# A change to a kernel

A Trainium2 kernel in raw Bass. Each change is traced through the code before it is run; then its result is given, and at the end why.

## The inputs

From the reference program:

~~~python
kernel_name = 'mk_vit_tower_d1_tok_img768_r4_e944db'
~~~

The reference program's inputs, by name, type and shape:

~~~text
x: float32 [64, 4, 96, 96]
L0_tok_ln1_g: float32 [4096]
L0_tok_ln1_b: float32 [4096]
L0_tok_W_proj: float32 [4096, 192]
L0_tok_b_proj: float32 [192]
L0_tok_ln2_g: float32 [192]
L0_tok_ln2_b: float32 [192]
L0_attn_theta: float32 [96]
L0_attn_W_combine: float32 [192, 96]
L0_ffn_router_w: float32 [8, 192]
L0_ffn_Wg: float32 [8, 768, 192]
L0_ffn_Wu: float32 [8, 768, 192]
L0_ffn_Wd: float32 [8, 192, 768]
~~~

## The kernel

This version passes the check below. Parts that the changes do not touch are left out, as marked.

~~~python
import math
from contextlib import ExitStack
import concourse.bass as bass
from concourse import mybir
def vit_tower(nc, x, ln1_g, ln1_b, w_proj, b_proj, ln2_g, ln2_b, theta, w_comb, router,
              w_exp, out, slot_x, pair_y):
    f32 = mybir.dt.float32
    f16 = mybir.dt.float16
    bf16 = mybir.dt.bfloat16
    i32 = mybir.dt.int32
    u32 = mybir.dt.uint32
    ALU = mybir.AluOpType
    ACT = mybir.ActivationFunctionType
    AX = mybir.AxisListType.X
    TILES, P, KT, TOKX = x.shape
    TOK = TOKX - 1
    ONE_Q = TOK // 32 * 32
    D = w_proj.shape[1]
    D2 = D - P
    KD = KT * P
    SEQ = 9
    IMGS = TOK // SEQ
    NTOK = out.shape[0]
    LAST = NTOK - (TILES - 1) * TOK
    Q = theta.shape[0]
    HEADS = 12
    DK = Q // HEADS
    HB = 4
    HA = HEADS // HB
    DX = DK + 1
    E, _, EW = w_exp.shape
    HID = 768
    W2 = 2 * HID
    BLK = 256
    STEPS = HID // BLK
    HT = BLK // P
    CHUNK = P
    CHUNKS = (2 * NTOK + E * (CHUNK - 1)) // CHUNK
    FIRST = 4
    ROW = D + (P - D2) + 1
    NP = 8
    PW = EW // NP
    STAGES = 6
    GROUPS = [(0, 2), (2, 4), (4, 5)]
    EPS = 1e-5
    BIG = 512.0
    MAGIC = 1.5 * 2.0 ** 23
    TWO_PI_A = 6.28125
    TWO_PI_B = 2 * math.pi - TWO_PI_A
    RSQRT_SEED = float(0x5F3759DF)
    EARLY = 4
    EARLY_VEC = 8
    def on_pool(n):
        return n >= EARLY_VEC
    def splits(n):
        return sum(on_pool(i) == on_pool(n) for i in range(n + 1))
    def spread(ap, dim, n):
        shape = list(ap.shape)
        shape[dim] = n
        return ap.broadcast_to(shape)
    ctx = ExitStack()
    with ctx:
        def sb(name, shape, dt=f32):
            return ctx.enter_context(nc.sbuf_tensor(name, shape, dt))
        def sem(name):
            return ctx.enter_context(nc.semaphore(name))
        experts = sb("experts", [P, E * EW])
        flat = experts[:, :]
        hi_w = flat.bitcast(f16)
        lo_w = flat.bitcast(bf16)
        at = EARLY * EW
        gw = flat[:, at:at + KT * (D + 1)].rearrange("p (k d) -> p k d", k=KT)
        at += KT * (D + 1)
        xbuf = flat[:, at:at + 2 * KT * TOKX].rearrange("p (b k t) -> p b k t", b=2, k=KT)
        at += 2 * KT * TOKX
        GS = 4
        NG = KT // GS
        sq = flat[:, at:at + 2 * GS * TOK].rearrange("p (b k t) -> p b k t", b=2, k=GS)
        at += 2 * GS * TOK
        ssq = flat[:, at:at + 2 * GS * TOK].rearrange("p (b k t) -> p b k t", b=2, k=GS)
        at += 2 * GS * TOK
        def carve(size, dt=f32):
            nonlocal at
            at += size
            assert at <= E * EW
            return flat[:, at - size:at].bitcast(dt)
        diff = carve(P, i32)
        part = carve(TOK, i32)
        imgd = carve(TOK, i32).rearrange("p (i r) -> p i r", i=IMGS)
# ... lines 90 to 96 left out
        wraw = flat[:, 2 * EW:2 * EW + KT * D].rearrange("p (k d) -> p k d", k=KT)
        stage = sb("stage", [P, STAGES, PW])
        gcol = sb("gcol", [P, KT])
        bcol = sb("bcol", [P, KT])
# ... lines 101 to 104 left out
        before = sb("before", [P, P], bf16)
# ... lines 106 to 134 left out
        QAB = TILES * 2 * HEADS * 4 * DK // 2
        PRB = HB * HA * TOK
        ANG = 3 * 3 * Q
# ... lines 138 to 144 left out
        TP = TOK + 1
# ... lines 146 to 172 left out
        def reuse_shared(words, dt=f32):
            nonlocal at2
            at2 += words
            assert at2 <= QAB + PRB + ANG
            return shared[:, at2 - words:at2].bitcast(dt)
        xc = reuse_shared(4 * ROW).rearrange("p (j w) -> p j w", j=4)
        x1h = reuse_shared(2 * CHUNK, f16).rearrange("p (j k t) -> p j k t", j=2, k=2)
# ... lines 180 to 188 left out
        PARTS = 2 * D
        late = yy.rearrange("p a t d -> p (a t d)").bitcast(f16)
        parts = late[:, 0:TILES * PARTS].rearrange("p (t c) -> p t c", t=TILES)
        picks = late[:, TILES * PARTS:TILES * (PARTS + 3 * CHUNK)].rearrange("p (b t c) -> p b t c", b=3, t=TILES)
        got = yy
        BANK = 512
        ps = ctx.enter_context(nc.psum_tensor("ps", [P, 8 * BANK], f32))
        def pcol(b, off, n, rows=P):
            return ps[0:rows, b * BANK + off:b * BANK + off + n]
        Y_BANKS = (3, 6)
        ps_qT = pcol(7, 0, BANK).bitcast(f16)
        def emb_at(t):
            return t * 256
        def ssq_at(t):
            return (7 * BANK + 400 if t < 2 else t // 2 * BANK + 500) + t
        def in_group(g, off, n, rows):
            return ps[0:rows, g * BANK + off:g * BANK + off + n]
        LOGITS = BANK - 2 * E
        w_in = [sem(f"w_in{j}") for j in range(4)]
# ... lines 208 to 211 left out
        consts_in = sem("consts_in")
        stage_in = [sem(f"stage_in{j}") for j in range(STAGES)]
        hi_done = sem("hi_done")
        split_vec = sem("split_vec")
        split_pool = sem("split_pool")
        blank_out = sem("blank_out")
        pool_consts = sem("pool_consts")
# ... lines 219 to 275 left out
        N_CONSTS = 7 * 16
        KC = KT // 4
        def wait_x(eng, t, j):
            if t == 0:
                eng.wait_ge(x0_in[j], 16)
            else:
                eng.wait_ge(x_in[t % 2], 16 * ((t + 1) // 2))
        def take_rest(eng, ops, n):
            e, j = divmod(n, NP)
            to = 2 * e * EW + j * PW
            eng.wait_ge(hi_done, n + 1)
            ops.tensor_tensor(lo_w[:, to + EW:to + EW + PW], stage[:, n % STAGES, :], hi_w[:, to:to + PW],
                              ALU.subtract).then_inc(split_pool if on_pool(n) else split_vec, 1)
        block = ctx.enter_context(nc.Block())
        @block.sync
        def _(sp):
            def load_x(t):
                if t >= 2:
                    sp.wait_ge(tok_done, t - 1)
                    sp.wait_ge(sq_ready, NG * (t - 1))
                sp.dma_start(xbuf[:, t % 2], x[t]).then_inc(x_in[t % 2], 16)
            def load_piece(n):
                e, j = divmod(n, NP)
                k = n % STAGES
                if n >= STAGES:
                    sp.wait_ge(split_pool if on_pool(n - STAGES) else split_vec, splits(n - STAGES))
                sp.dma_start(stage[:, k, :], w_exp[e, :, j * PW:(j + 1) * PW]).then_inc(stage_in[k], 16)
            sp.dma_start(gcol[:, :], ln1_g).then_inc(gain_in, 16)
            wsrc = w_proj.rearrange("(p k) d -> p k d", p=P)
            for j in range(4):
                ks = slice(j * KC, (j + 1) * KC)
                sp.dma_start(wraw[:, ks, :], wsrc[:, ks, :]).then_inc(w_in[j], 16)
                sp.dma_start(xbuf[:, 0, ks, :], x[0, :, ks, :]).then_inc(x0_in[j], 16)
            sp.dma_start(bcol[:, :], ln1_b).then_inc(bias_in, 16)
            load_x(1)
            for dst, src in ((theta_b, theta), (ln2g_b, ln2_g), (ln2b_b, ln2_b), (bproj_b, b_proj)):
                sp.dma_start(dst[:, :], spread(src.rearrange("(o n) -> o n", o=1), 0, P)).then_inc(consts_in, 16)
            sp.dma_start(wcomb[:, :], w_comb).then_inc(consts_in, 16)
            sp.dma_start(rt1[:, :], router[0:P, :]).then_inc(consts_in, 16)
            sp.dma_start(rt2[:, :], router[P:D, :]).then_inc(consts_in, 16)
            for n in range(0, STAGES):
                load_piece(n)
            load_x(2)
            for n in range(STAGES, 9):
                load_piece(n)
            load_x(3)
            for n in range(9, 14):
                load_piece(n)
            load_x(4)
            sp.wait_ge(pool_consts, 1)
            slots = slot_x.rearrange("(c p) w -> p c w", p=CHUNK)
            sp.dma_start(slots[:, :, 0:ROW - 1], spread(blank[:, :].rearrange("p (o w) -> p o w", o=1), 1, CHUNKS)).then_inc(blank_out, 16)
            sp.dma_start(slots[:, :, ROW - 1:ROW].bitcast(i32), spare_pair[:, :].rearrange("p (c o) -> p c o", o=1),
                         allow_slow_non_contiguous=True).then_inc(blank_out, 16)
            for n in range(14, NP * E):
                load_piece(n)
            sp.wait_ge(scattered, 16 * 2 * TILES)
            def load_chunk(c, j, reuse):
                if reuse:
                    sp.wait_ge(y_out[j % 2], 8 * (c - j) + (16 * (j // 2) - 16))
                sp.dma_start(xc[:, j, :], slot_x[bass.ts(c, CHUNK), :]).then_inc(xc_in[j], 16)
            for j in range(4):
                load_chunk(j, j, False)
            with sp.Fori(1, CHUNKS // 4) as i:
                for j in range(4):
                    load_chunk(4 * i + j, j, True)
            for k in range(2):
                sp.wait_ge(y_out[k], 16 * (CHUNKS // 2))
            for a, n, rows in ((0, TILES - 1, TOK), (TILES - 1, 1, LAST)):
                for k in range(2):
                    r0 = k * NTOK + a * TOK
                    sp.dma_start(got[0:rows, k, a:a + n, :],
                                 pair_y[r0:r0 + n * rows, :].rearrange("(t p) d -> p t d", p=rows)).then_inc(got_in, 16)
            sp.wait_ge(res_ready, TILES)
            for a, n, rows in ((0, TILES - 1, TOK), (TILES - 1, 1, LAST)):
                sp.dma_start(out[a * TOK:a * TOK + n * rows, :].rearrange("(t p) d -> p t d", p=rows),
                             h0[0:rows, a:a + n, :]).then_inc(out_done, 16)
            sp.wait_ge(out_done, 32)
        @block.gpsimd
        def _(pool):
            steps = [0]
            def link(ins):
                steps[0] += 1
                ins.then_inc(pchain, 1)
                pool.wait_ge(pchain, steps[0])
            g = nc.gpsimd
            g.memset(ones[:, :], 1.0)
            g.memset(halfpi[:, :], math.pi / 2)
            g.memset(blank[:, :], 0.0)
            g.memset(ones_b[:, :], 1.0)
            g.memset(qx[:, :, :, :], 1.0)
            for c in range(CHUNKS // 2):
                g.memset(pow8[:, :, c:c + 1], 8.0 ** c)
            link(g.iota(diff[:, :], pattern=[[-1, P]], base=0, channel_multiplier=1))
            for b in range(HB):
                r = slice(32 * b, 32 * b + 32)
                link(g.iota(part[r, :], pattern=[[0, TOK]], base=0, channel_multiplier=1))
                link(g.iota(imgd[r, :, :], pattern=[[1, IMGS], [0, SEQ]], base=0, channel_multiplier=-1))
            g.iota(e_iota_i[:, :], pattern=[[1, E]], base=0, channel_multiplier=0)
            g.iota(c_iota_i[:, :, :], pattern=[[1, CHUNKS], [0, E]], base=0, channel_multiplier=0)
            g.iota(m_iota_i[:, :, :], pattern=[[0, E], [CHUNK, TILES]], base=0, channel_multiplier=0)
            for t in range(TILES):
                for k in range(2):
                    g.iota(xs[:, t, k, ROW - 1:ROW].bitcast(i32), pattern=[[0, 1]], base=k * NTOK + t * TOK, channel_multiplier=1)
            g.iota(validi[:, :], pattern=[[TOK, TILES]], base=0, channel_multiplier=1)
            g.iota(spare_pair[:, :], pattern=[[CHUNK, CHUNKS]], base=2 * NTOK, channel_multiplier=1).then_inc(pool_consts, 1)
            for t in range(TILES):
                acc = ssq[:, t % 2]
                for j in range(1, NG):
                    n = NG * t + j
                    pool.wait_ge(sq_ready, n + 1)
                    added = (NG - 1) * t + j
                    g.tensor_tensor(acc, acc, sq[:, added % 2], ALU.add).then_inc(sq_used, 1)
                    pool.wait_ge(sq_used, added)
                g.tensor_tensor(acc[:, 0:2], acc[:, 0:2], acc[:, 2:4], ALU.add).then_inc(ssq_ready, 1)
            for n in range(NP * E):
                if on_pool(n):
                    take_rest(pool, g, n)
            pool.wait_ge(blank_out, 32)
            pool.wait_ge(xs_ready, len(GROUPS))
            pool.wait_ge(pos_ready, 1)
            for t in range(TILES):
                rows = TOK if t < TILES - 1 else LAST
                for k in range(2):
                    pool.indirect_dma_start(
                        out=slot_x, out_offset=bass.IndirectOffsetOnAxis(ap=posi[0:rows, k, t:t + 1], axis=0),
                        in_=xs[0:rows, t, k, :], in_offset=None).then_inc(scattered, 16)
            for c in range(CHUNKS):
                pool.wait_ge(xc_in[c % 4], 16 * (c // 4 + 1))
                pool.wait_ge(y_ready, c + 1)
                pool.indirect_dma_start(
                    out=pair_y, out_offset=bass.IndirectOffsetOnAxis(ap=xc[:, c % 4, ROW - 1:ROW].bitcast(u32), axis=0),
                    in_=yc[:, c % 2, :], in_offset=None).then_inc(y_out[c % 2], 16)
        @block.scalar
        def _(sc):
            a = nc.scalar
            def squares(t, j0, j1):
                for j in range(j0, j1):
                    n = NG * t + j
                    wait_x(sc, t, j * GS // KC)
                    if j == 0 and t >= 2:
                        sc.wait_ge(ssq_done, t - 1)
                    if j > 0 and (NG - 1) * t + j > 2:
                        sc.wait_ge(sq_used, (NG - 1) * t + j - 2)
                    dst = ssq[:, t % 2] if j == 0 else sq[:, ((NG - 1) * t + j) % 2]
                    a.activation(dst, xbuf[:, t % 2, j * GS:(j + 1) * GS, 0:TOK], ACT.Square).then_inc(sq_ready, 1)
            def high_part(n):
                e, j = divmod(n, NP)
                to = 2 * e * EW + j * PW
                if n == NP * 2:
                    sc.wait_ge(csum_ready, 1)
                if n == NP * EARLY:
                    sc.wait_ge(tok_done, TILES)
                    sc.wait_ge(ssq_done, TILES)
                    sc.wait_ge(blank_out, 32)
                sc.wait_ge(stage_in[n % STAGES], 16 * (n // STAGES + 1))
                a.copy(hi_w[:, to:to + PW], stage[:, n % STAGES, :]).then_inc(hi_done, 1)
            def cosine(n, dst, src):
                sc.wait_ge(abs_ready, n + 1)
                a.activation(dst, src, ACT.Sin, bias=halfpi[0:TOK, 0:1], scale=-1.0).then_inc(cos_ready, 1)
            def turned(t):
                sc.wait_ge(qT_done, t + 1)
                a.copy(qabT[:, :, 0:TOK], ps_qT[:, 0:2 * HA * TP].rearrange("p (g t) -> p g t", t=TP)[:, :, 0:TOK]).then_inc(qT_ready, 1)
            def attend(t):
                sc.wait_ge(scores_done, t + 1)
                if t >= 1:
                    sc.wait_ge(pv_done, t)
                a.activation(probs[0:TOK].rearrange("p b a t -> p b (a t)"),
                             ps[0:TOK, 3 * BANK:7 * BANK].rearrange("p (b n) -> p b n", b=HB)[:, :, 0:HA * TOK],
                             ACT.Exp, scale=DK ** -0.5).then_inc(probs_ready, 1)
            def outputs(g):
                t0, t1 = GROUPS[g]
                n = t1 - t0
                sc.wait_ge(oT_done, g + 1)
                if g:
                    sc.wait_ge(proj_done, g)
                a.copy(oT[:, 0:n, :], in_group(g, 0, n * TOK, Q).rearrange("p (t c) -> p t c", t=n)).then_inc(oT_ready, 1)
            def rows(g):
                t0, t1 = GROUPS[g]
                n = t1 - t0
                sc.wait_ge(xn_ready, g + 1)
                sc.wait_ge(xnT_done, g + 1)
                if g:
                    sc.wait_ge(logits_done, g)
                a.copy(xnT[:, 0, 0:n, :], in_group(g, 0, n * TOK, P).rearrange("p (t c) -> p t c", t=n))
                a.copy(xnT[0:D2, 1, 0:n, :], in_group(g, 2 * TOK, n * TOK, D2).rearrange("p (t c) -> p t c", t=n)).then_inc(xnT_ready, 1)
                a.copy(parts[0:TOK, t0:t1, 0:D], xs[0:TOK, t0:t1, 0, 0:D]).then_inc(parts_high, 1)
                for k in range(2):
                    if k:
                        a.copy(xs[0:TOK, t0:t1, k, 0:D], xs[0:TOK, t0:t1, 0, 0:D])
                    last = a.copy(xs[0:TOK, t0:t1, k, D:ROW - 1], xs[0:TOK, t0:t1, 0, P:D])
                last.then_inc(xs_ready, 1)
            def high_parts(n0, n1):
                for n in range(n0, n1):
                    high_part(n)
            sc.wait_ge(pool_consts, 1)
            squares(0, 0, NG)
            squares(1, 0, NG // 2)
            for j in range(4):
                squares(1, 4 + j, 5 + j)
                high_part(j)
            for j in range(NG):
                squares(2, j, j + 1)
                if j == 2:
                    sc.wait_ge(tok_done, 2)
                    a.copy(c1_row, ps[ONE_Q:TOKX, emb_at(0):emb_at(0) + D]).then_inc(c1_ready, 1)
                if j in (0, 1, 5, 6, 7):
                    high_part(4 + j - (3 if j > 1 else 0))
            cosine(0, ctheta[0:TOK, :], ang[0:TOK, 0, 0, :])
            for j in range(NG):
                squares(3, j, j + 1)
                if j > 2:
                    high_part(6 + j)
            cosine(1, ang[0:TOK, 1, 0:2], ang[0:TOK, 0, 0:2])
            squares(4, 0, 3)
            turned(0)
            squares(4, 3, 5)
            attend(0)
            turned(1)
            squares(4, 5, NG)
            attend(1)
            high_parts(14, 20)
            cosine(2, ang[0:TOK, 1, 0:2], ang[0:TOK, 0, 0:2])
            high_parts(20, 24)
            turned(2)
            high_part(24)
            attend(2)
            turned(3)
            high_parts(25, 31)
            cosine(3, ang[0:TOK, 1, 0:1], ang[0:TOK, 0, 0:1])
            attend(3)
            high_parts(31, 37)
            turned(4)
            outputs(0)
            attend(4)
            high_parts(37, 42)
            outputs(1)
            rows(0)
            outputs(2)
            rows(1)
            high_parts(42, 46)
            rows(2)
            high_parts(46, 50)
            sc.wait_ge(gap_ready, 1)
            a.activation(gexp[:, :], gap[:, :], ACT.Exp).then_inc(gexp_ready, 1)
            high_parts(50, NP * E)
            def silu(n, s):
                sc.wait_ge(gu_done, n + 1)
                if not (isinstance(n, int) and n < 2):
                    sc.wait_ge(hid_ready, n - 1)
                a.activation(act[:, s % 2, :], pcol(s % 3, 0, BLK), ACT.Silu).then_inc(act_ready, 1)
            def hidden_high(n, s):
                sc.wait_ge(hidT_done, n + 1)
                a.copy(hh[:, s % 2], pcol(4 + s % 2, 0, BLK).rearrange("p (h t) -> p h t", h=HT)).then_inc(hh_ready, 1)
            def rows_picked(c):
                sc.wait_ge(xcT_done, c + 1)
                a.copy(x1h[:, c % 2], pcol(7, 0, 2 * CHUNK).rearrange("p (k t) -> p k t", k=2)).then_inc(xh_ready, 1)
                a.copy(x1l[:, c % 2, :], pcol(7, 2 * CHUNK, CHUNK)).then_inc(xcT_ready, 1)
            def rows_high(c, j):
                if isinstance(c, int) and c < FIRST:
                    return rows_picked(c)
                sc.wait_ge(xcT_done, c + 1)
                a.copy(x1h[:, j % 2], pcol(7, 0, 2 * CHUNK).rearrange("p (k t) -> p k t", k=2)).then_inc(xh_ready, 1)
            def round4(first, last, c0, n0):
                for s in range(4 * STEPS):
                    j, r = divmod(s, STEPS)
                    silu(n0 + s, s)
                    if not (first and s == 0):
                        hidden_high(n0 + (s - 1), s - 1)
                    if r == 1 and not (last and j == 3):
                        rows_high(c0 + (j + 1), j + 1)
            rows_high(0, 0)
            round4(True, False, 0, 0)
            with sc.Fori(1, CHUNKS // 4 - 1) as i:
                round4(False, False, 4 * i, i * (4 * STEPS))
            round4(False, True, CHUNKS - 4, (CHUNKS - 4) * STEPS)
            hidden_high(CHUNKS * STEPS - 1, CHUNKS * STEPS - 1)
        @block.vector
        def _(dve):
            v = nc.vector
            steps = [0]
            def link(ins):
                steps[0] += 1
                ins.then_inc(vchain, 1)
                dve.wait_ge(vchain, steps[0])
            def rests(n0, n1):
                for n in range(n0, n1):
                    if not on_pool(n):
                        take_rest(dve, v, n)
            def rsqrt(var, t0, t1):
                vv, y, w = (rs[0:TOK, i, t0:t1] for i in (1, 0, 2))
                link(v.tensor_scalar(vv, var, 1.0, EPS, ALU.mult, ALU.add))
                link(v.tensor_scalar(rsi[0:TOK, t0:t1], vv.bitcast(i32), -0.5, RSQRT_SEED, ALU.mult, ALU.add))
                at = rsi[0:TOK, t0:t1].bitcast(f32)
                for _ in range(3):
                    link(v.scalar_tensor_tensor(w, at, -0.5, at, ALU.mult, ALU.mult))
                    link(v.tensor_tensor(w, w, vv, ALU.mult))
                    link(v.scalar_tensor_tensor(y, w, 1.5, at, ALU.add, ALU.mult))
                    at = y
            def normalize(dst, src, t0, t1):
                for t in range(t0, t1):
                    last = v.bn_stats(bns[0:TOK, t, :], src(t))
                link(last)
                for t in range(t0, t1):
                    last = v.bn_aggr(mv[0:TOK, t, :], bns[0:TOK, t, :])
                link(last)
                rsqrt(mv[0:TOK, t0:t1, 1], t0, t1)
                for t in range(t0, t1):
                    d = dst(t)
                    last = v.tensor_scalar(d, src(t)[:, 0:d.shape[1]], mv[0:TOK, t, 0:1], rs[0:TOK, 0, t:t + 1], ALU.subtract, ALU.mult)
                return last
            def reduce_angle(src, dst):
                link(v.tensor_scalar(dst(0), src, 1 / (2 * math.pi), MAGIC, ALU.mult, ALU.add))
                v.tensor_scalar(dst(1), dst(0), MAGIC, -TWO_PI_A, ALU.subtract, ALU.mult)
                link(v.tensor_scalar(dst(2), dst(0), MAGIC, -TWO_PI_B, ALU.subtract, ALU.mult))
                link(v.tensor_tensor(dst(0), dst(1), src, ALU.add))
                link(v.tensor_tensor(dst(1), dst(0), dst(2), ALU.add))
                v.scalar_tensor_tensor(dst(0), dst(1), -1.0, dst(1), ALU.mult, ALU.max).then_inc(abs_ready, 1)
            dve.wait_ge(gain_in, 16)
            v.memset(gw[:, :, D:D + 1], 1.0)
            for j in range(4):
                dve.wait_ge(w_in[j], 16)
                ks = slice(j * KC, (j + 1) * KC)
                v.tensor_tensor(gw[:, ks, 0:D], wraw[:, ks, :], spread(gcol[:, ks].rearrange("p (k o) -> p k o", o=1), 2, D),
                                ALU.mult).then_inc(gw_ready, 1)
            dve.wait_ge(pool_consts, 1)
            v.tensor_scalar(ident[:, :], diff[:, :], 0.0, None, ALU.is_equal)
            v.tensor_scalar(ident_h[:, :], diff[:, :], 0.0, None, ALU.is_equal)
            v.tensor_scalar(before[:, :], diff[:, :], 0.0, None, ALU.is_lt)
            img = imgd[:, :, :].rearrange("p i r -> p (i r)")
            v.tensor_scalar(mask_f[:, 0, :], img, 0.0, None, ALU.is_equal)
            link(v.tensor_scalar(mask_f[:, 1, :], img, 0.0, BIG, ALU.is_equal, ALU.mult))
            v.scalar_tensor_tensor(mask[:, 0, :], part[:, :], float(IMGS), mask_f[:, 0, :], ALU.is_equal, ALU.add)
            link(v.tensor_scalar(mask_f[:, 2, :], part[:, :], float(IMGS), -BIG, ALU.is_equal, ALU.mult))
            v.tensor_tensor(mask[:, 1, :], mask_f[:, 2, :], mask_f[:, 1, :], ALU.add)
            link(v.tensor_copy(own[:, :], validi[:, 0:1]))
            v.tensor_scalar(slot_iota[:, :], diff[:, :], -1.0, own[:, :], ALU.mult, ALU.add)
            v.tensor_copy(e_iota[:, :], e_iota_i[:, :])
            v.tensor_copy(c_iota[:, :, :], c_iota_i[:, :, :])
            v.tensor_copy(m_iota[:, :, :], m_iota_i[:, :, :])
            v.tensor_scalar(pick_one, part[ONE_Q:TOKX, :], float(TOK - ONE_Q), None, ALU.is_equal)
            v.memset(either[:, TILES, :], 0.0)
            v.memset(topf[:, :, :], 0.0)
            v.memset(top[:, :, :], 0.0)
            v.tensor_scalar(valid[:, :], validi[:, :], float(NTOK), None, ALU.is_lt).then_inc(vec_consts, 1)
            dve.wait_ge(vec_consts, 1)
            dve.wait_ge(bias_in, 16)
            link(v.tensor_tensor(wraw, wraw, spread(bcol[:, :].rearrange("p (k o) -> p k o", o=1), 2, D), ALU.mult))
            v.tensor_reduce(csum, wraw.rearrange("p k d -> p d k"), AX, ALU.add).then_inc(csum_ready, 1)
            dve.wait_ge(consts_in, N_CONSTS)
            reduce_angle(theta_b[0:TOK, :], lambda i: ang[0:TOK, i, 0, :])
            rests(0, EARLY_VEC)
            dve.wait_ge(c_bcast, 1)
            v.tensor_copy(c1[0:TOK, :], pcol(6, 0, D, TOK))
            link(v.tensor_tensor(c2[:, :], pcol(6, D, D), bproj_b[:, :], ALU.add))
            def front(g):
                t0, t1 = GROUPS[g]
                n = t1 - t0
                dve.wait_ge(tok_done, t1)
                dve.wait_ge(ssq_done, t1)
                nm, msq, var = (small[0:TOK, i, t0:t1] for i in range(3))
                emb = ps[0:TOK, emb_at(t0):emb_at(t0) + n * 256].rearrange("p (t c) -> p t c", c=256)
                link(v.tensor_scalar(nm, emb[:, :, D], -1.0 / KD, None, ALU.mult))
                link(v.tensor_tensor(msq, nm, nm, ALU.mult))
                link(v.scalar_tensor_tensor(var, ps[0:TOK, ssq_at(t0):ssq_at(t0) + n], 1.0 / KD, msq, ALU.mult, ALU.subtract))
                rsqrt(var, t0, t1)
                for t in range(t0, t1):
                    last = v.scalar_tensor_tensor(y0[0:TOK, t, :], c1[0:TOK, :], small[0:TOK, 0, t:t + 1], emb[:, t - t0, 0:D], ALU.mult, ALU.add)
                link(last)
                for t in range(t0, t1):
                    last = v.scalar_tensor_tensor(y1[0:TOK, t, :], y0[0:TOK, t, :], rs[0:TOK, 0, t:t + 1], c2[0:TOK, :], ALU.mult, ALU.add)
                link(last)
                link(normalize(lambda t: y0[0:TOK, t, :], lambda t: y1[0:TOK, t, :], t0, t1))
                row = lambda w: spread(w[0:TOK, :].rearrange("p (o d) -> p o d", o=1), 1, n)
                link(v.tensor_tensor(y1[0:TOK, t0:t1, :], y0[0:TOK, t0:t1, :], row(ln2g_b), ALU.mult))
                link(v.tensor_tensor(h0[0:TOK, t0:t1, :], y1[0:TOK, t0:t1, :], row(ln2b_b), ALU.add))
                link(normalize(lambda t: y0[0:TOK, t, 0:Q], lambda t: h0[0:TOK, t, :], t0, t1))
                dve.wait_ge(cos_ready, g + 1)
                reduce_angle(y0[0:TOK, t0:t1, 0:Q], lambda i: ang[0:TOK, i, 0:n, :])
                dve.wait_ge(cos_ready, g + 2)
                qg = qx[0:TOK, t0:t1, :, 0:DK]
                v.tensor_tensor(qg, ang[0:TOK, 1, 0:n, :].rearrange("p t (h d) -> p t h d", d=DK),
                                spread(ctheta[0:TOK, :].rearrange("p (o h d) -> p o h d", o=1, d=DK), 1, n), ALU.mult).then_inc(q_ready, 1)
                dve.wait_ge(q_ready, g + 1)
                if g:
# ... lines 661 to 665 left out
                for t in range(n):
                    for side in range(2):
                        for part_n in range(2):
                            src = spread(qh[0:TOK, part_n, t, :].rearrange("p (h o d) -> p h o d", o=1, d=DK), 2, 2)
                            dst = qab[0:TOK, t0 + t, side]
                            dst = dst[:, :, part_n:4:2, :] if side == 0 else dst[:, :, 2 * part_n:2 * part_n + 2, :]
                            last = v.tensor_copy(dst, src)
                    last.then_inc(qab_ready, 1)
            def weighed(g):
                t0, t1 = GROUPS[g]
                n = t1 - t0
                dve.wait_ge(pv_done, t1)
                if g:
                    dve.wait_ge(oT_done, g)
                pv = in_group(g, 0, n * HEADS * DX, TOK).rearrange("p (h d) -> p h d", d=DX)
                rd = rden[0:TOK, 0:n, :].rearrange("p t h -> p (t h)")
                link(v.reciprocal(rd, pv[:, :, DK]))
                v.tensor_tensor(o[0:TOK, 0:n, :].rearrange("p t (h d) -> p (t h) d", d=DK), pv[:, :, 0:DK],
                                spread(rd.rearrange("p (h o) -> p h o", o=1), 2, DK), ALU.mult).then_inc(o_ready, 1)
            def normed(g):
                t0, t1 = GROUPS[g]
                n = t1 - t0
                dve.wait_ge(proj_done, g + 1)
                link(v.tensor_tensor(h1[0:TOK, t0:t1, :], h0[0:TOK, t0:t1, :],
                                     in_group(g, 0, n * 256, TOK).rearrange("p (t c) -> p t c", c=256)[:, :, 0:D], ALU.add))
                normalize(lambda t: xs[0:TOK, t, 0, 0:D], lambda t: h1[0:TOK, t, :], t0, t1).then_inc(xn_ready, 1)
            def low_parts(g):
                t0, t1 = GROUPS[g]
                dve.wait_ge(parts_high, g + 1)
                v.tensor_tensor(parts[0:TOK, t0:t1, D:P + P], xs[0:TOK, t0:t1, 0, P:D], parts[0:TOK, t0:t1, P:D], ALU.subtract)
                v.tensor_tensor(parts[0:TOK, t0:t1, P + P:], xs[0:TOK, t0:t1, 0, 0:P], parts[0:TOK, t0:t1, 0:P],
                                ALU.subtract).then_inc(parts_ready, 1)
            def pick(c, step):
                to, second = picks[0:TOK, c % 2], picks[0:TOK, 2]
                slots = spread(slot_iota[0:TOK, :].rearrange("p (o c) -> p o c", o=1), 1, TILES)
                if step < 2:
                    if step == 0 and c >= 2:
                        dve.wait_ge(xcT_done, c - 1)
                    if step == 1 and c >= 1:
                        dve.wait_ge(picks_ready, c)
                    link(v.tensor_tensor(second if step else to, slots, spread(posc[0:TOK, c, step, :].rearrange("p (t o) -> p t o", o=1), 2, CHUNK),
                                         ALU.is_equal))
                else:
                    v.tensor_tensor(to, to, second, ALU.add).then_inc(picks_ready, 1)
            def choose():
                dve.wait_ge(logits_done, len(GROUPS))
                for g, (t0, t1) in enumerate(GROUPS):
                    last = v.tensor_copy(logit[0:TOK, t0:t1, :], in_group(g, LOGITS, (t1 - t0) * E, TOK).rearrange("p (t e) -> p t e", e=E))
                link(last)
                for t in range(TILES):
                    last = v.max(top[0:TOK, t, :], logit[0:TOK, t, :])
                link(last)
                for t in range(TILES):
                    last = v.max_index(topi[0:TOK, t, :], top[0:TOK, t, :], logit[0:TOK, t, :])
                link(last)
                link(v.tensor_copy(topf[0:TOK, :, :], topi[0:TOK, :, :]))
# ... lines 722 to 771 left out
            def gate(n, s):
                dve.wait_ge(act_ready, n + 1)
                if not (isinstance(n, int) and n < 2):
                    dve.wait_ge(hidT_done, n - 1)
                v.tensor_tensor(hid[:, s % 2, :], act[:, s % 2, :], pcol(s % 3, BLK, BLK), ALU.mult).then_inc(hid_ready, 1)
            def hidden_low(n, s):
                dve.wait_ge(hh_ready, n + 1)
                v.tensor_tensor(hl[:, s % 2], pcol(4 + s % 2, 0, BLK).rearrange("p (h t) -> p h t", h=HT), hh[:, s % 2],
                                ALU.subtract).then_inc(hidT_ready, 1)
            def rows_low(c, j):
                dve.wait_ge(xh_ready, c + 1)
                v.tensor_tensor(x1l[:, j % 2, :], pcol(7, 0, CHUNK), x1h[:, j % 2, 0, :], ALU.subtract)
                v.tensor_tensor(x1h[D2:P, j % 2, 1, :], ps[D2:P, 7 * BANK + CHUNK:7 * BANK + 2 * CHUNK], x1h[D2:P, j % 2, 1, :],
                                ALU.subtract).then_inc(xcT_ready, 1)
            def finish(c, j, reuse):
                dve.wait_ge(down_done, c + 1)
                if reuse:
                    dve.wait_ge(y_out[j % 2], 8 * (c - j) + 16 * (j // 2))
                v.tensor_copy(yc[:, j % 2, :], pcol(Y_BANKS[j % 2], 0, D)).then_inc(y_ready, 1)
            def round4(first, last, c0, n0):
                for s in range(4 * STEPS):
                    j, r = divmod(s, STEPS)
                    gate(n0 + s, s)
                    if not (first and s == 0):
                        hidden_low(n0 + (s - 1), s - 1)
                    if r == 1 and not (last and j == 3) and not (first and j + 1 < FIRST):
                        rows_low(c0 + (j + 1), j + 1)
                    if first and j < FIRST - 2:
                        pick(j + 2, r)
                    if r == 2 and not (first and j == 0):
                        if j == 0:
                            dve.wait_ge(down_done, c0)
                            dve.wait_ge(y_out[1], 8 * c0 - 16)
                            v.tensor_copy(yc[:, 1, :], pcol(Y_BANKS[1], 0, D)).then_inc(y_ready, 1)
                        else:
                            finish(c0 + (j - 1), j - 1, not (first and j - 1 < 2))
            round4(True, False, 0, 0)
            with dve.Fori(1, CHUNKS // 4 - 1) as i:
                round4(False, False, 4 * i, i * (4 * STEPS))
            round4(False, True, CHUNKS - 4, (CHUNKS - 4) * STEPS)
            hidden_low(CHUNKS * STEPS - 1, CHUNKS * STEPS - 1)
            finish(CHUNKS - 1, 3, True)
            dve.wait_ge(got_in, 64)
            for t in range(TILES):
                rows = TOK if t < TILES - 1 else LAST
                last = v.scalar_tensor_tensor(h1[0:rows, t, :], got[0:rows, 0, t, :], wsel[0:rows, 0, t:t + 1], h1[0:rows, t, :], ALU.mult, ALU.add)
            link(last)
            for t in range(TILES):
                rows = TOK if t < TILES - 1 else LAST
                v.scalar_tensor_tensor(h0[0:rows, t, :], got[0:rows, 1, t, :], wsel[0:rows, 1, t:t + 1], h1[0:rows, t, :], ALU.mult, ALU.add).then_inc(res_ready, 1)
        @block.tensor
        def _(pe):
            mm = nc.tensor.matmul
            tr = nc.tensor.transpose
            def embed(t, k0, k1):
                m = TOKX if t == 0 else TOK
                dst = ps[0:m, emb_at(t):emb_at(t) + D + 1]
                for k in range(k0, k1):
                    if k % KC == 0 and (t == 0 or k == 0):
                        wait_x(pe, t, k // KC)
                        if t == 0:
                            pe.wait_ge(gw_ready, k // KC + 1)
                    last = mm(dst, xbuf[:, t % 2, k, 0:m], gw[:, k, :], start=k == 0, stop=k == KT - 1)
                if k1 == KT:
                    last.then_inc(tok_done, 1)
            def square_sum(t):
                pe.wait_ge(ssq_ready, t + 1)
                for i in range(2):
                    last = mm(ps[0:TOK, ssq_at(t):ssq_at(t) + 1], ssq[:, t % 2, i, :], ones[:, 0:1], start=i == 0, stop=i == 1)
                last.then_inc(ssq_done, 1)
            def turn_queries(t):
                pe.wait_ge(qab_ready, t + 1)
                if t >= 1:
                    pe.wait_ge(qT_ready, t)
                for side in range(2):
                    for a in range(HA):
                        j = side * HA + a
                        src = qab[0:TOK, t, side, a * HB:(a + 1) * HB].rearrange("p h r d -> p (h r d)")
                        last = tr(ps_qT[:, j * TP:j * TP + TOK], src, ident_h[0:TOK, 0:TOK])
                last.then_inc(qT_done, 1)
            def scores(t):
                pe.wait_ge(qT_ready, t + 1)
                for b in range(HB):
                    r = slice(32 * b, 32 * b + 32)
                    dst = ps[0:TOK, (3 + b) * BANK:(3 + b) * BANK + HA * TOK]
                    mm(dst, mask[r, 0, :], spread(mask[r, 1:2, :], 1, HA), start=True, stop=False)
                    for a in range(HA):
                        last = mm(dst[:, a * TOK:(a + 1) * TOK], qabT[r, a, 0:TOK], qabT[r, HA + a, 0:TOK], start=False, stop=a == HA - 1)
                last.then_inc(scores_done, 1)
            def weigh(t):
                pe.wait_ge(probs_ready, t + 1)
                g, i = divmod(t, 2)
                for h in range(HEADS):
                    a, b = divmod(h, HB)
                    c = g * BANK + (i * HEADS + h) * DX
                    last = mm(ps[0:TOK, c:c + DX], probs[0:TOK, b, a, :], qx[0:TOK, t, h, :], start=True, stop=True)
                last.then_inc(pv_done, 1)
            def project(g):
                t0, t1 = GROUPS[g]
                pe.wait_ge(o_ready, g + 1)
                for i in range(t1 - t0):
                    last = tr(in_group(g, i * TOK, TOK, Q), o[0:TOK, i, :], ident[0:TOK, 0:TOK])
                last.then_inc(oT_done, 1)
                pe.wait_ge(oT_ready, g + 1)
                for i in range(t1 - t0):
                    last = mm(in_group(g, i * 256, D, TOK), oT[:, i, :], wcomb[:, :], start=True, stop=True)
                last.then_inc(proj_done, 1)
            def turn_normed(g):
                t0, t1 = GROUPS[g]
                pe.wait_ge(xn_ready, g + 1)
                for i in range(t1 - t0):
                    tr(in_group(g, i * TOK, TOK, P), xs[0:TOK, t0 + i, 0, 0:P], ident[0:TOK, 0:TOK])
                    last = tr(in_group(g, (2 + i) * TOK, TOK, D2), xs[0:TOK, t0 + i, 0, P:D], ident[0:TOK, 0:TOK])
                last.then_inc(xnT_done, 1)
            def route(g):
                t0, t1 = GROUPS[g]
                pe.wait_ge(xnT_ready, g + 1)
                for i in range(t1 - t0):
                    mm(in_group(g, LOGITS + i * E, E, TOK), xnT[:, 0, i, :], rt1[:, :], start=True, stop=False)
                    last = mm(in_group(g, LOGITS + i * E, E, TOK), xnT[0:D2, 1, i, :], rt2[:, :], start=False, stop=True)
                last.then_inc(logits_done, 1)
# ... lines 893 to 946 left out
            TOP = 8 ** (CHUNKS // 2) - 1
            for k in range(2):
                pe.reg_mov(word[k], pe.value_load(wordsi[0:1, k:k + 1], min_val=0, max_val=TOP))
            def pick_rows(c):
                pe.wait_ge(picks_ready, c + 1)
                pe.wait_ge(parts_ready, len(GROUPS))
                if c:
                    pe.wait_ge(xcT_ready, c)
                for part_n in range(3):
                    for t in range(TILES):
                        rows = TOK if t < TILES - 1 else LAST
                        last = mm(pcol(7, part_n * CHUNK, CHUNK), parts[0:rows, t, part_n * P:(part_n + 1) * P], picks[0:rows, c % 2, t, :],
                                  start=t == 0, stop=t == TILES - 1)
                last.then_inc(xcT_done, 1)
            def turn_rows(c, j):
                if isinstance(c, int) and c < FIRST:
                    return pick_rows(c)
                pe.wait_ge(xc_in[j % 4], 4 * (c - j % 4) + 16)
                pe.wait_ge(xcT_ready, c)
                tr(pcol(7, 0, CHUNK), xc[:, j % 4, 0:P], ident[:, :])
                tr(pcol(7, CHUNK, CHUNK), xc[:, j % 4, P:P + CHUNK], ident[:, :]).then_inc(xcT_done, 1)
            def part_w(which, off, col, n):
                return (hi_w if which == 0 else lo_w)[:, bass.ds(off + (which * EW + col), n)]
            def gate_up(n, s, off):
                if not (isinstance(n, int) and n < 3):
                    pe.wait_ge(hid_ready, n - 2)
                j, r = divmod(s, STEPS)
                dst = pcol(s % 3, 0, 2 * BLK)
                k1, k2 = 2 * BLK * r, W2 + 2 * BLK * r
                mm(dst, x1h[:, j % 2, 0, :], part_w(0, off, k1, 2 * BLK), start=True, stop=False)
                mm(dst, x1h[:, j % 2, 0, :], part_w(1, off, k1, 2 * BLK), start=False, stop=False)
                mm(dst, x1l[:, j % 2, :], part_w(0, off, k1, 2 * BLK), start=False, stop=False)
                mm(dst, x1h[:, j % 2, 1, :], part_w(0, off, k2, 2 * BLK), start=False, stop=False)
                mm(dst, x1h[:, j % 2, 1, :], part_w(1, off, k2, 2 * BLK), start=False, stop=True).then_inc(gu_done, 1)
            def turn_hidden(n, s):
                pe.wait_ge(hid_ready, n + 1)
                if not (isinstance(n, int) and n < 2):
                    pe.wait_ge(hidT_ready, n - 1)
                for h in range(HT):
                    last = tr(pcol(4 + s % 2, h * P, P), hid[:, s % 2, h * P:(h + 1) * P], ident[:, :])
                last.then_inc(hidT_done, 1)
            def down(c, n, s, off):
                y = pcol(Y_BANKS[s // STEPS % 2], 0, D)
                pe.wait_ge(hidT_ready, n + 1)
                r = s % STEPS
                if r == 0 and not (isinstance(c, int) and c < 2):
                    pe.wait_ge(y_ready, c - 1)
                for h in range(HT):
                    k = r * HT + h
                    col = 2 * W2 + k * D
                    end = k == STEPS * HT - 1
                    mm(y, hh[:, s % 2, h, :], part_w(0, off, col, D), start=k == 0, stop=False)
                    mm(y, hh[:, s % 2, h, :], part_w(1, off, col, D), start=False, stop=False)
                    last = mm(y, hl[:, s % 2, h, :], part_w(0, off, col, D), start=False, stop=end)
                if r == STEPS - 1:
                    last.then_inc(down_done, 1)
            def offset(k):
                return pe.snap(offs[k], min_val=0, max_val=(E - 1) * 2 * EW)
            def round4(first, last, c0, n0):
                for s in range(4 * STEPS):
                    j, r = divmod(s, STEPS)
                    if r == 0:
                        w0 = pe.snap(word[0], min_val=0, max_val=TOP)
                        pe.reg_mov(offs[j % 2], ((w0 >> (3 * j)) & 7) * (2 * EW))
                    off = offset(j % 2)
                    if r == 0:
                        pe.wait_ge(xcT_ready, c0 + (j + 1))
                    gate_up(n0 + s, s, off)
                    if not (first and s < 1):
                        turn_hidden(n0 + (s - 1), s - 1)
                    if r == 1 and not (last and j == 3):
                        turn_rows(c0 + (j + 1), j + 1)
                    if not (first and s < 2):
                        jd = (s - 2) // STEPS
                        down(c0 + jd, n0 + (s - 2), s - 2, offset(jd % 2))
                w0 = pe.snap(word[0], min_val=0, max_val=TOP)
                w1 = pe.snap(word[1], min_val=0, max_val=TOP)
                pe.reg_mov(word[0], (w0 >> 12) | ((w1 & 4095) << 12))
                pe.reg_mov(word[1], w1 >> 12)
            turn_rows(0, 0)
            for split, total in ((split_pool, sum(map(on_pool, range(NP * E)))), (split_vec, sum(not on_pool(n) for n in range(NP * E)))):
                pe.wait_ge(split, total)
            round4(True, False, 0, 0)
            with pe.Fori(1, CHUNKS // 4 - 1) as i:
                round4(False, False, 4 * i, i * (4 * STEPS))
            round4(False, True, CHUNKS - 4, (CHUNKS - 4) * STEPS)
            S = CHUNKS * STEPS
            down(CHUNKS - 1, S - 2, S - 2, offset(1))
            turn_hidden(S - 1, S - 1)
            down(CHUNKS - 1, S - 1, S - 1, offset(1))
def kernel(x, L0_tok_ln1_g, L0_tok_ln1_b, L0_tok_W_proj, L0_tok_b_proj, L0_tok_ln2_g, L0_tok_ln2_b,
           L0_attn_theta, L0_attn_W_combine, L0_ffn_router_w, L0_ffn_Wg, L0_ffn_Wu, L0_ffn_Wd):
    import numpy as np
    import concourse.bacc as bacc
    from concourse.bass_utils import run_bass_kernel_spmd
    P, PATCH, SEQ, IMGS, TILES, BLK = 128, 32, 9, 13, 5, 256
    x = np.asarray(x)
    B, C, H, W = x.shape
    tok = x.reshape(B, C, H // PATCH, PATCH, W // PATCH, PATCH).transpose(0, 2, 4, 3, 5, 1).reshape(B * SEQ, -1)
    K = tok.shape[1]
    KT = K // P
    TOK = IMGS * SEQ
    full = np.zeros((TILES * TOK, K), tok.dtype)
    full[:B * SEQ] = tok
    full = np.concatenate([full.reshape(TILES, TOK, K), np.ones((TILES, 1, K), tok.dtype)], axis=1)
    xt = full.reshape(TILES, TOK + 1, P, KT).transpose(0, 2, 3, 1)
    Wg, Wu, Wd = (np.asarray(a) for a in (L0_ffn_Wg, L0_ffn_Wu, L0_ffn_Wd))
    E, HID, D = Wg.shape
    gu = np.stack([Wg.transpose(0, 2, 1).reshape(E, D, HID // BLK, BLK),
                   Wu.transpose(0, 2, 1).reshape(E, D, HID // BLK, BLK)], axis=3).reshape(E, D, 2 * HID)
    wd = Wd.transpose(0, 2, 1).reshape(E, HID // P, P, D).transpose(0, 2, 1, 3).reshape(E, P, -1)
    w_exp = np.concatenate([gu[:, :P], np.concatenate([gu[:, P:], gu[:, P:]], axis=1), wd], axis=2)
    ins = {
        "x_t": xt,
        "ln1_g": np.asarray(L0_tok_ln1_g).reshape(P, KT), "ln1_b": np.asarray(L0_tok_ln1_b).reshape(P, KT),
        "w_proj": np.asarray(L0_tok_W_proj), "b_proj": np.asarray(L0_tok_b_proj),
        "ln2_g": np.asarray(L0_tok_ln2_g), "ln2_b": np.asarray(L0_tok_ln2_b),
# ... lines 1064 to 1068 left out
    args = [nc.dram_tensor(k, a.shape, mybir.dt.from_np(a.dtype), kind="ExternalInput").ap() for k, a in ins.items()]
    n_tok = B * SEQ
    chunks = (2 * n_tok + E * (P - 1)) // P
    args.append(nc.dram_tensor("out", (n_tok, D), mybir.dt.float32, kind="ExternalOutput").ap())
    args.append(nc.dram_tensor("slot_x", (chunks * P, 2 * P + 1), mybir.dt.float32, kind="Internal").ap())
    args.append(nc.dram_tensor("pair_y", (2 * n_tok + chunks * P, D), mybir.dt.float32, kind="Internal").ap())
    vit_tower(nc, *args)
    r = run_bass_kernel_spmd(nc, [ins], core_ids=[0])
    return r.results[0]["out"].reshape(B, SEQ, D)
~~~

## The check

Each version is built for the chip and then run in the instruction-level simulator with its race detector on. The run must end, and the outputs must be finite and agree with the reference within bounds. A version can fail by a data race, a semaphore race, a deadlock, NaN or inf, wrong values, a read of memory that it has not written, or a refusal by the build. The simulator fills memory that was never written with NaN and refuses most reads of bytes that still belong to an earlier tile. The race detector takes semaphore waits and drains, with what follows from them, as order. Queue order serves between TensorE's matmuls and transposes, except in the row-tile case below; on another engine it does not order a compute instruction's write after an earlier compute instruction's read, whatever the distance. It also counts as data races, when nothing orders them, two engines on one PSUM bank and 32-partition quadrant, reads included; two matmuls from different row tiles of one tiling mode into one bank and quadrant; and two Pool instructions in which different Q7 cores both read or both write the same 16 partitions, the cores being counted from each operand's start partition. A wait on an engine's compute instruction covers its earlier compute instructions. Most reads of SBUF or PSUM bytes last written under another tensor's name are refused, padding included.

## Change 1, to the kernel above

~~~diff
--- before.py
+++ after.py
@@ -49,11 +49,12 @@
     TWO_PI_B = 2 * math.pi - TWO_PI_A
     RSQRT_SEED = float(0x5F3759DF)
     EARLY = 4
-    EARLY_VEC = 8
+    AHEAD = 42
+    LATE_STEP = 2
     def on_pool(n):
-        return n >= EARLY_VEC
+        return n >= NP
     def splits(n):
-        return sum(on_pool(i) == on_pool(n) for i in range(n + 1))
+        return n - NP + 2 if on_pool(n) else n + 1
     def spread(ap, dim, n):
         shape = list(ap.shape)
         shape[dim] = n
@@ -379,6 +380,7 @@
                     g.iota(xs[:, t, k, ROW - 1:ROW].bitcast(i32), pattern=[[0, 1]], base=k * NTOK + t * TOK, channel_multiplier=1)
             g.iota(validi[:, :], pattern=[[TOK, TILES]], base=0, channel_multiplier=1)
             g.iota(spare_pair[:, :], pattern=[[CHUNK, CHUNKS]], base=2 * NTOK, channel_multiplier=1).then_inc(pool_consts, 1)
+            pool.sem_inc(split_pool, 1)
             for t in range(TILES):
                 acc = ssq[:, t % 2]
                 for j in range(1, NG):
@@ -388,9 +390,8 @@
                     g.tensor_tensor(acc, acc, sq[:, added % 2], ALU.add).then_inc(sq_used, 1)
                     pool.wait_ge(sq_used, added)
                 g.tensor_tensor(acc[:, 0:2], acc[:, 0:2], acc[:, 2:4], ALU.add).then_inc(ssq_ready, 1)
-            for n in range(NP * E):
-                if on_pool(n):
-                    take_rest(pool, g, n)
+            for n in range(NP, AHEAD):
+                take_rest(pool, g, n)
             pool.wait_ge(blank_out, 32)
             pool.wait_ge(xs_ready, len(GROUPS))
             pool.wait_ge(pos_ready, 1)
@@ -400,7 +401,12 @@
                     pool.indirect_dma_start(
                         out=slot_x, out_offset=bass.IndirectOffsetOnAxis(ap=posi[0:rows, k, t:t + 1], axis=0),
                         in_=xs[0:rows, t, k, :], in_offset=None).then_inc(scattered, 16)
+            late = 4
             for c in range(CHUNKS):
+                if c < late:
+                    todo = NP * E - AHEAD
+                    for n in range(AHEAD + todo * c // late, AHEAD + todo * (c + 1) // late):
+                        take_rest(pool, g, n)
                 pool.wait_ge(xc_in[c % 4], 16 * (c // 4 + 1))
                 pool.wait_ge(y_ready, c + 1)
                 pool.indirect_dma_start(
@@ -494,31 +500,32 @@
             turned(1)
             squares(4, 5, NG)
             attend(1)
-            high_parts(14, 20)
             cosine(2, ang[0:TOK, 1, 0:2], ang[0:TOK, 0, 0:2])
-            high_parts(20, 24)
+            high_parts(14, 21)
             turned(2)
-            high_part(24)
             attend(2)
             turned(3)
-            high_parts(25, 31)
+            high_parts(21, 27)
             cosine(3, ang[0:TOK, 1, 0:1], ang[0:TOK, 0, 0:1])
             attend(3)
-            high_parts(31, 37)
+            high_parts(27, 32)
             turned(4)
             outputs(0)
             attend(4)
-            high_parts(37, 42)
+            high_parts(32, 36)
             outputs(1)
             rows(0)
             outputs(2)
             rows(1)
-            high_parts(42, 46)
+            high_parts(36, 39)
             rows(2)
-            high_parts(46, 50)
+            high_parts(39, AHEAD)
             sc.wait_ge(gap_ready, 1)
             a.activation(gexp[:, :], gap[:, :], ACT.Exp).then_inc(gexp_ready, 1)
-            high_parts(50, NP * E)
+            def late_parts(s):
+                for n in range(AHEAD + LATE_STEP * s, AHEAD + LATE_STEP * (s + 1)):
+                    if n < NP * E:
+                        high_part(n)
             def silu(n, s):
                 sc.wait_ge(gu_done, n + 1)
                 if not (isinstance(n, int) and n < 2):
@@ -540,6 +547,8 @@
                 for s in range(4 * STEPS):
                     j, r = divmod(s, STEPS)
                     silu(n0 + s, s)
+                    if first:
+                        late_parts(s)
                     if not (first and s == 0):
                         hidden_high(n0 + (s - 1), s - 1)
                     if r == 1 and not (last and j == 3):
@@ -624,7 +633,7 @@
             v.tensor_reduce(csum, wraw.rearrange("p k d -> p d k"), AX, ALU.add).then_inc(csum_ready, 1)
             dve.wait_ge(consts_in, N_CONSTS)
             reduce_angle(theta_b[0:TOK, :], lambda i: ang[0:TOK, i, 0, :])
-            rests(0, EARLY_VEC)
+            rests(0, NP)
             dve.wait_ge(c_bcast, 1)
             v.tensor_copy(c1[0:TOK, :], pcol(6, 0, D, TOK))
             link(v.tensor_tensor(c2[:, :], pcol(6, D, D), bproj_b[:, :], ALU.add))
@@ -1008,8 +1017,11 @@
                     if r == 0:
                         w0 = pe.snap(word[0], min_val=0, max_val=TOP)
                         pe.reg_mov(offs[j % 2], ((w0 >> (3 * j)) & 7) * (2 * EW))
+                        wanted = pe.snap(((w0 >> (3 * j)) & 7) * NP + 1, min_val=1, max_val=NP * E)
                     off = offset(j % 2)
                     if r == 0:
+                        if first:
+                            pe.wait_ge(split_pool, wanted)
                         pe.wait_ge(xcT_ready, c0 + (j + 1))
                     gate_up(n0 + s, s, off)
                     if not (first and s < 1):
@@ -1024,9 +1036,9 @@
                 pe.reg_mov(word[0], (w0 >> 12) | ((w1 & 4095) << 12))
                 pe.reg_mov(word[1], w1 >> 12)
             turn_rows(0, 0)
-            for split, total in ((split_pool, sum(map(on_pool, range(NP * E)))), (split_vec, sum(not on_pool(n) for n in range(NP * E)))):
-                pe.wait_ge(split, total)
+            pe.wait_ge(split_vec, NP)
             round4(True, False, 0, 0)
+            pe.wait_ge(split_pool, splits(NP * E - 1))
             with pe.Fori(1, CHUNKS // 4 - 1) as i:
                 round4(False, False, 4 * i, i * (4 * STEPS))
             round4(False, True, CHUNKS - 4, (CHUNKS - 4) * STEPS)
~~~

### Trace

1. Hunks in order.
   - Constants: `EARLY_VEC` goes, and `AHEAD = 42`, `LATE_STEP = 2` come. `on_pool` keeps threshold 8 (as NP). `splits` becomes a closed form with one extra on the Pool side.
   - Pool: `pool.sem_inc(split_pool, 1)` after the iotas.
   - Pool: the early rest loop now covers pieces 8..41.
   - Pool: the remaining pieces move into the first four trips of the chunk loop, ahead of that trip's waits.
   - Scalar: `high_parts` is regrouped, `cosine(2)` moves up, the early part stops at 42, and `late_parts(s)` is called after `silu` in the first round.
   - Vector: `rests(0, NP)`.
   - Tensor: `wanted` register and a wait on `split_pool` per chunk in the first round. Before it only `split_vec` is awaited; after it, the full `split_pool`.
   - The sync block is not touched.

2. Sizes. `STEPS = 768 // 256 = 3`, so a round has 12 steps. E comes from a shape; the mask `& 7` bounds it by 8, and the old `high_parts(50, NP * E)` suggests `NP * E` above 50, so E is 7 or 8. With E = 8 there are 64 pieces, and `todo = 64 - 42 = 22`. The late parts offer 2 * 12 = 24 places, enough for 22; the guard `if n < NP * E` drops the last two. Every high part is written once: 0..13 early, then 14-20, 21-26, 27-31, 32-35, 36-38, 39-41, then 42..63. No gap.

3. Does the new `splits` count match the increments? Vector piece n gives n + 1, with total 8, matching `pe.wait_ge(split_vec, NP)`. On Pool, `sem_inc` gives 1, piece 8 brings it to 2 = 8 - 8 + 2, and piece 63 to 57. `load_piece(14)` waits for `splits(8)` = 2, which is piece 8 exactly. The final wait is 57. Consistent.

4. Does `wanted` cover the expert? For expert e the last piece is 8e + 7, whose count is 8e + 1, exactly `e * NP + 1`. For e = 0 it is 1, met by the `sem_inc`, and the vector wait covers pieces 0..7. The bound max 64 is above 57. A wait on a lower count cannot be met by another piece, since all increments come from one Pool stream in issue order and the bare increment precedes the first rest. Closed by the `splits` form.

5. Does moving `cosine(2)` ahead of pieces 14.. make a cycle? It waits `abs_ready >= 3`, set by `front(1)`, which needs `tok_done` and `ssq_done` 4. Tile 3 is loaded before piece 9, and `squares(4, ...)` already precedes this point. Part of `front` is left out, so its inner waits cannot be checked in full. Nothing printed there needs a piece from 14 on.

6. Do the regrouped high parts keep their guards? The conditions at n = 16 (`csum_ready`) and n = 32 (`tok_done`, `ssq_done`, `blank_out`) sit inside `high_part` and follow the number wherever it is called. Later parts are issued after them on the same engine. The late lines write only the experts' own regions, and tensor reads of them are held by step 4's wait. This closes.

7. Pool chunk loop by hand, E = 8, `late = 4`:
   - c = 0: 42 + 0 to 42 + 22 // 4 = 47, so pieces 42..46.
   - c = 1: to 42 + 11 = 53, pieces 47..52.
   - c = 2: to 42 + 16 = 58, pieces 53..57.
   - c = 3: to 64, pieces 58..63.

   All are covered once. Between the pieces of c = 0 and those of c = 1 stand `pool.wait_ge(xc_in[c % 4], 16 * (c // 4 + 1))`, that is `xc_in[0] >= 16`, and `y_ready >= 1`.

8. Who increments `xc_in[0]`? Only `load_chunk` in the sync block: `sp.dma_start(xc[:, j, :], ...).then_inc(xc_in[j], 16)`. The sync block is printed in full. Its order is: `for n in range(14, NP * E): load_piece(n)`, then `sp.wait_ge(scattered, 16 * 2 * TILES)`, then `load_chunk(j, j, False)`. So the first chunk load comes after all 64 pieces have been issued. Can SP issue them all before Pool passes c = 0?

9. SP by hand.
   - Piece 47 waits for `splits(41)` = 35, given by the early Pool loop.
   - Pieces 48..52 wait for `splits(42..46)` = 36..40. Pool gives these at c = 0 before its `xc_in` wait, given hi parts 42..46.
   - Piece 53 waits for `splits(47)` = 41. Piece 47's rest belongs to c = 1, and Pool is standing in c = 0 at `xc_in[0] >= 16`.

   SP therefore stops at `load_piece(53)` and never reaches `load_chunk(0)`. Pool waits for SP, and SP waits for Pool.

10. Is there another way out? `xc_in` has no other increment in the printed Pool, Scalar or SP code, and the vector engine does not take part in these loads. `split_pool` has no increment beyond `sem_inc` and the Pool rests. `stage` has six slots, so piece 53 reuses slot 5, held by piece 47, and the wait is exact. With E = 7 the same happens: `todo` = 14, c = 0 takes 42..44, and `load_piece(51)` waits on piece 45 while 51 is below 56. The cycle does not depend on data or timing.

11. Does the machine reach that point? Pieces 42..46 need `late_parts(0..2)`, behind `silu(0..2)`. Chunk 0 wants its expert's pieces; a low expert is covered by the early 42. If an expert needed pieces beyond 42 that soon, Tensor would stall even earlier, also as a hang. The Scalar engine proceeds to `late_parts(5)`, which is 52 and 53; `high_part(53)` waits for `stage_in[5]` and stops too, so Tensor cannot finish the round.

12. Other first faults: `wait_ge` with a snapped register value is a form of operand akin to the loop expressions already in use. The Trainium skill does not say more about it. No new unordered access was found: the late rests write `lo_w` regions read only after `split_pool` waits.

13. Weighing: the counts, coverage and weight guards close. The fault is the ordering across SP and Pool: chunk loads stand behind all piece loads, while the rests that release the last pieces now stand behind a chunk load. It holds on every schedule, so the run is expected to stop with SP in `load_piece(53)` and Pool on `xc_in[0]`.

Verdict before the run: it deadlocks (chance of passing: 3 in 100).

### Result

The version deadlocked.

~~~text
DeadlockException: Deadlock detected!
simulate(): machine quiescent with 10 timeline(s) still parked — deadlock:
  Core 0: SP waits for PL, PL waits for SP.
  The program has branches, so an instruction said to be still to come may never run.
  Core 0: SP is stuck at I-183 (DMACopy, kernel.py:303): split_pool (Sem121) is 40 and must be >= 41. PL I-546 (TensorTensor, kernel.py:288) would add 1, but comes 3 instructions after I-541, where PL is stuck; 16 more instructions would add to it.
  Core 0: PL is stuck at I-541 (EventSemaphore, just before kernel.py:412): xc_in0 (Sem163) is 0 and must be >= 16. SP I-205 (DMACopy, kernel.py:337) would add 16, but comes 11 instructions after I-183, where SP is stuck; 1 more instruction would add to it.
  Core 0: PE is stuck at I-5519 (FusedRegOps, just before kernel.py:1007): hidT_ready (Sem175) is 4 and must be >= 5. DVE I-1904 (TensorTensor, kernel.py:788) would add 1, but DVE is stuck at it; 31 more instructions would add to it.
  Core 0: DVE is stuck at I-1904 (TensorTensor, kernel.py:788): hh_ready (Sem174) is 4 and must be >= 5. ACT I-989 (TensorCopy, kernel.py:536) would add 1, but comes 1 instruction after I-987, where ACT is stuck; 3
~~~

## Trying a fix

Steps 7 to 9 found this: SP's `split_pool` 40 of 41 is piece 53 awaiting piece 47; Pool's `xc_in0` 0 of 16 is chunk 0. The message is cut at ACT. Every late rest must precede Pool's chunk waits, since reordering SP alone leaves `y_ready` behind ACT's `high_part(53)`.

~~~diff
--- before.py
+++ after.py
@@ -402,10 +402,7 @@
                         out=slot_x, out_offset=bass.IndirectOffsetOnAxis(ap=posi[0:rows, k, t:t + 1], axis=0),
                         in_=xs[0:rows, t, k, :], in_offset=None).then_inc(scattered, 16)
-            late = 4
+            for n in range(AHEAD, NP * E):
+                take_rest(pool, g, n)
             for c in range(CHUNKS):
-                if c < late:
-                    todo = NP * E - AHEAD
-                    for n in range(AHEAD + todo * c // late, AHEAD + todo * (c + 1) // late):
-                        take_rest(pool, g, n)
                 pool.wait_ge(xc_in[c % 4], 16 * (c // 4 + 1))
                 pool.wait_ge(y_ready, c + 1)
~~~

Late rests now need only `hi_done`, so SP can issue piece 63 and then `load_chunk(0)`. ACT finishes the high parts at step 10. Tensor's `turn_rows(4)` follows `gate_up(10)`, and the vector wait on `y_out` comes at step 11, so neither closes a cycle. The counts still end at 57. The remaining risks are a first-round chunk choosing an expert beyond the pieces ready by its step, and a hidden race around the register wait. Chance of passing: 85 in 100.

The patched version passed the check.

The run confirms that both cycles are gone and the counts close; it was not run on a chip. The patch cures the fault but gives up the rests between chunk scatters: the first scatter to `pair_y` follows the rest of piece 63. "Every late rest must precede" is too strong: with SP's order kept, only rests through 57 must. Also to mend: chunk 0 on expert 5 or above would hang at `wanted`, before `silu(0)` releases `late_parts(0)`. In the same way chunk 1 or 2 on expert 6 or above, or chunk 3 on expert 7, would hang. The passing run shows only that its own data avoid these cases.

## Why change 1 failed

The rule is in the code: a wait is safe only if the increment it counts does not stand behind that same wait through the other queues. In the starting kernel SP had the same order, but Pool did its own rests before the scatters and chunk waits, so each reused stage slot came free without a chunk. A chip would hang too; the Trainium skill's page on debugging hangs names unsatisfiable semaphore waits as a cause.

The trace in hindsight. Steps 7 to 10 decided it and hold. The 16 further increments plus one bring 40 to 57, which confirms E = 8 in step 2 and the total in step 3. Step 11's `late_parts(5)`, "which is 52 and 53", names the second way round, through `y_ready`, that a reordering of SP alone would leave. Step 5 rested partly on left-out lines of `front`; the failing run had already passed that place. Step 12's register-valued wait was built, and the patched version passed with it.

To carry over. When work that frees a ring slot moves behind a wait on another queue, list that queue's issue order up to the awaited increment and check that no earlier load there needs the moved work. Then check the second wait in the same trip as well (here `y_ready`), since it can close the cycle again.
